# A change to a kernel

A Trainium2 kernel in raw Bass for eight cores. Each change is traced through the code before it is run; then its result is given, and at the end why.

## The inputs

From the reference program:

~~~python
kernel_name = 'mk_macaron_d2_jaxref_r4_f19e78'
~~~

The reference program's inputs, by name, type and shape, before any split over the cores:

~~~text
L0_attn_x: float32 [2, 2048, 256]
L0_attn_q_w: float32 [256, 256]
L0_attn_k_w: float32 [256, 256]
L0_attn_v_w: float32 [256, 256]
L0_attn_Wq: float32 [16, 16, 16]
L0_attn_Wk: float32 [16, 16, 16]
L0_attn_g_w: float32 [256, 256]
L0_attn_g_b: float32 [256]
L0_attn_base_decay_logits: float32 [16, 16]
L0_attn_out_w: float32 [256, 256]
L0_attn_out_b: float32 [256]
L0_attn_ln_g: float32 [256]
L0_attn_ln_b: float32 [256]
L0_ffn_Win: float32 [256, 64]
L0_ffn_bin_: float32 [64]
L0_ffn_W1: float32 [64, 16]
L0_ffn_b1: float32 [64, 16]
L0_ffn_W2: float32 [64, 16]
L0_ffn_b2: float32 [64]
L0_ffn_Wout: float32 [64, 256]
L0_ffn_bout: float32 [256]
L1_attn_Wq: float32 [256, 256]
L1_attn_Wk: float32 [256, 256]
L1_attn_Wv: float32 [256, 256]
L1_attn_Wo: float32 [256, 256]
L1_attn_bo: float32 [256]
L1_ffn_wqkv: float32 [2, 256, 1536]
L1_ffn_q_scale: float32 [2, 64]
L1_ffn_k_scale: float32 [2, 64]
L1_ffn_wo: float32 [2, 512, 256]
L1_ffn_ln_g: float32 [2, 256]
L1_ffn_ln_b: float32 [2, 256]
L1_ffn_w1: float32 [2, 256, 1364]
L1_ffn_b1: float32 [2, 1364]
L1_ffn_w2: float32 [2, 682, 256]
L1_ffn_b2: float32 [2, 256]
~~~

## The kernel

This version passes the check below. Parts that the changes do not touch are left out, as marked.

~~~python
from contextlib import ExitStack
import numpy as np
import concourse.bass as bass
from concourse import mybir
ACT = mybir.ActivationFunctionType
ALU = mybir.AluOpType
AX_X = mybir.AxisListType.X
F32 = mybir.dt.float32
BF16 = mybir.dt.bfloat16
F32R = mybir.dt.float32r
I32 = mybir.dt.int32
P = 128
NCORES = 8
BATCHES = 2
B, T, D = 1, 2048, 256
NT = B * T // P
WT = T // P
# ... lines 18 to 20 left out
NG = NT // G
EPS = 1e-5
QT = 6
QN = QT * P
# ... lines 25 to 30 left out
def pipeline(units, unroll, stages, each_step=None):
    def program(eng):
        last_lag = max(lag for lag, _ in stages)
        for n in range(units + last_lag):
            for lag, stage in stages:
                if 0 <= n - lag < units:
                    stage(n - lag, (n - lag) % unroll)
            if each_step:
                each_step(n)
    return program
def after_first(n):
    return n > 0
def wait_reuse(eng, sem, unit, depth, per=1):
    if unit >= depth:
        eng.wait_ge(sem, (unit - (depth - 1)) * per)
def wait_apart(eng, *waits):
    for sem, count in waits:
        if count > 0:
            eng.wait_ge(sem, count)
# ... lines 50 to 62 left out
    def __init__(self, sb, name, g=G):
# ... lines 64 to 69 left out
    def __init__(self, S, name="ln"):
# ... lines 71 to 74 left out
        at = (n * b.g + j) * D
# ... lines 76 to 88 left out
        at = (n * b.g + j) * D
        nc.vector.tensor_scalar(z[:, p if slot is None else slot, j, :], x[:, at:at + D], b.mean_var[:, p, j, 0:1],
                                b.rstd[:, p, j:j + 1], ALU.subtract, ALU.mult).then_inc(z_ready, 1)
class KanWeights:
    NF, MT = 64, 8
    LOADS = 6
    def __init__(self, nc, c, c_early, w):
        sb = lambda name, shape, dt=F32: c.enter_context(nc.sbuf_tensor("kan_" + name, shape, dt))
        sb_early = lambda name, shape: c_early.enter_context(nc.sbuf_tensor("kan_" + name, shape, F32))
        NF, MT = self.NF, self.MT
# ... lines 99 to 108 left out
    def load(self, eng, loaded):
        for to, src in self.copies:
            eng.dma_start(to, src).then_inc(loaded, 16)
def token_wise_kan(nc, x, ident, kan, consts, arrived=None, loaded=None, W=None, inner=None, prefetch=None):
    NF, MT = kan.NF, kan.MT
    with ExitStack() as c:
        sb = lambda name, shape, dt=F32: c.enter_context(nc.sbuf_tensor(f"ff{Sems.phases}_{name}", shape, dt))
        ps = lambda name, n: c.enter_context(nc.psum_tensor(f"ff{Sems.phases}_{name}", [P, n, 512], F32))
# ... lines 117 to 129 left out
        ps_t, ps_s, ps_b, ps_g, ps_o = ps("kan_pt", KD), ps("kan_ps", 1), ps("kan_pb", 2), ps("kan_pg", 1), ps("kan_po", 2)
        S = Sems(nc)
# ... lines 132 to 134 left out
        s_done, s_ready, split_a, split_ready = S("s_done"), S("s_ready"), S("split_a"), S("split_ready")
        spread_done, relu_done, g_halves, g_ready = S("spread_done"), S("relu_done"), S("g_done"), S("g_ready")
        out_done, x_done = S("out_done"), S("x_done")
        load = W.attention(S, 0, NG) if W else NoLoad()
# ... lines 139 to 142 left out
        with nc.Block() as block:
# ... lines 144 to 200 left out
            def _(act):
# ... lines 202 to 205 left out
                def turned(n, p):
                    wait_reuse(act, s_done, n, 2)
# ... lines 208 to 210 left out
                def s_out(n, p):
                    act.wait_ge(s_done, n + 1)
                    wait_reuse(act, split_ready, n, 2, 2)
                    nc.scalar.activation(s32[:, p, :], ps_s[:, 0, :], ACT.Identity, bias=b_in).then_inc(s_ready, 1)
                def relus(first, last):
                    def stage(n, p):
                        for j in range(first, last):
# ... lines 218 to 220 left out
                            nc.scalar.activation(h[:, j, :], ps_b[:, j % 2, :], ACT.Relu, bias=b1c[:, j:j + 1],
                                                 scale=w1c[:, j:j + 1]).then_inc(relu_done, 1)
# ... lines 223 to 226 left out
            def _(pe):
# ... lines 228 to 237 left out
                def project(n, p):
# ... lines 239 to 244 left out
                    last.then_inc(s_done, 1)
# ... lines 246 to 285 left out
class MemoryWeights:
    LOADS, SEL_LOADS = 8, 1
    def __init__(self, nc, c, w):
        sb = lambda name, shape, dt=F32: c.enter_context(nc.sbuf_tensor("mem_" + name, shape, dt))
# ... lines 290 to 303 left out
    def load(self, eng, loaded, sel_loaded):
        for to, src in self.copies:
            eng.dma_start(to, src).then_inc(loaded, 16)
        eng.dma_start(*self.sel_copy).then_inc(sel_loaded, 16)
def decay_memory(nc, x, ident, consts, w, loaded, sel_loaded):
    DH = 16
    with ExitStack() as c:
        sb = lambda name, shape, dt=F32: c.enter_context(nc.sbuf_tensor("mem_" + name, shape, dt))
# ... lines 312 to 316 left out
        with ExitStack() as c2:
            sb2 = lambda name, shape, dt=F32: c2.enter_context(nc.sbuf_tensor("mem_" + name, shape, dt))
            ps = lambda name, n: c2.enter_context(nc.psum_tensor("mem_" + name, [P, n, 512], F32))
# ... lines 320 to 336 left out
            with nc.Block() as block:
# ... lines 338 to 357 left out
                def _(act):
# ... lines 359 to 377 left out
                    def cast_sel(n, p):
                        if n == 0:
                            act.wait_ge(sel_loaded, 16)
                        some = slice(4 * n, 4 * n + 4)
                        nc.scalar.activation(w.sel[:, some, :], w.sel_f[:, some, :], ACT.Identity).then_inc(sel_cast, 1)
# ... lines 383 to 436 left out
                def _(pe):
# ... lines 438 to 477 left out
                    order = []
# ... lines 479 to 491 left out
def memory_scan(nc, q_r, k_g, v_p, decay, w):
    NC = T // GT
    UN = 4 * NC
    with ExitStack() as c:
        sb = lambda name, shape, dt=F32: c.enter_context(nc.sbuf_tensor("scan_" + name, shape, dt))
        ps = lambda name, n: c.enter_context(nc.psum_tensor("scan_" + name, [P, n, 512], F32))
# ... lines 498 to 502 left out
        S = Sems(nc)
# ... lines 504 to 582 left out
def memory_out(nc, x, consts, y, z, w):
    g, BANKS = 2, 4
    ng = NT // g
    with ExitStack() as c:
        sb = lambda name, shape, dt=F32: c.enter_context(nc.sbuf_tensor("mo_" + name, shape, dt))
# ... lines 588 to 590 left out
        ps_o = c.enter_context(nc.psum_tensor("mo_po", [P, BANKS, g * D], F32))
        S = Sems(nc)
        out_done, h_done, t2_done, x_done = (S(name) for name in ("out_done", "h_done", "t2_done", "x_done"))
        s = LnSems(S)
        with nc.Block() as block:
# ... lines 596 to 610 left out
            def _(dve):
# ... lines 612 to 625 left out
                def scale(n, p):
# ... lines 627 to 643 left out
MT = 6
# ... lines 645 to 649 left out
        self.size = size
        self.before = [sum(size[:n]) for n in range(len(size) + 1)]
# ... lines 652 to 670 left out
class LateNorm:
# ... lines 672 to 680 left out
        at = tile_at(self.first + tile)
        return self.inner[:, at:at + P], self.late[:, tile * P:(tile + 1) * P]
    def stats(self, dve, n, p):
        nc, groups = self.nc, self.groups
        dve.wait_ge(self.shifted[n], 32 * groups.size[n])
# ... lines 686 to 691 left out
    def scale(self, pool, n, p):
        ln_scale(self.nc, pool, self.ln, self.s, self.consts, n, p, self.groups.before[n + 1], self.groups.size[n])
class EnterInner:
# ... lines 695 to 706 left out
    def scale(self, pool, n, p):
# ... lines 708 to 724 left out
    own, before = n % 3, (n - 1) % 3
    return min(own, before), max(own, before), 2 if n == 0 else 0 if own < before else 1
class WeightLoad:
    COLS, RING = 512, 3
    def __init__(self, nc, S, stage, tag, matrices, steps):
        self.nc, self.stage, self.pieces = nc, stage, []
# ... lines 731 to 740 left out
    def issue(self, sp, n):
        for i, r, _, _, src in self.of_step(n):
            wait_reuse(sp, self.low_ready, i, self.RING)
            sp.dma_start(self.stage[:, r, :], src).then_inc(self.arrived[r], 16)
    def high(self, act, n):
        for i, r, high, _, _ in self.of_step(n):
            act.wait_ge(self.arrived[r], i // self.RING * 16 + 16)
# ... lines 748 to 757 left out
        self.stage = c.enter_context(nc.sbuf_tensor("lw_stage", [P, WeightLoad.RING, WeightLoad.COLS], F32))
# ... lines 759 to 770 left out
def window_attention(nc, inner, ident, consts, w, W, layer, masks, first, nt, skip, late, shifted, groups, norm):
    L_TURN, L_PROJ, L_QK, L_ATT, L_LATE = 0, 1, 2, 3, 4
# ... lines 773 to 775 left out
    with ExitStack() as c:
        sb = lambda name, shape, dt=F32: c.enter_context(nc.sbuf_tensor(tag + name, shape, dt))
# ... lines 778 to 801 left out
        ps = lambda name: c.enter_context(nc.psum_tensor(tag + name, [P, 512], F32))
        ps_qk = [ps("ps_q"), ps("ps_k")]
        ps_s = [ps("ps_s0"), ps("ps_s1")]
# ... lines 805 to 807 left out
        S = Sems(nc)
        load = W.mlp(S, layer, nt - 1)
        table_arrived = [S(f"table_in{i}") for i in range(3)]
        loaded, cleared, table_ready = S("loaded"), S("cleared"), S("table_ready")
# ... lines 812 to 817 left out
        s_done, max_done, nmx_ready, exp_done = S("s_done"), S("max_done"), S("nmx_ready"), S("exp_done")
        rsum_ready, p_turned, pT_ready = S("rsum_ready"), S("p_turned"), S("pT_ready")
        p_ready = [S("p_ready_first"), S("p_ready_second")]
        pv_done, oT_high, oT_low, wo_done, inner_done = (
# ... lines 822 to 828 left out
        with nc.Block() as block:
# ... lines 830 to 856 left out
            def _(pool):
                for part in hT:
                    nc.gpsimd.memset(part[:, 0, 1, 0:1].bitcast(F32), 0.0).then_inc(cleared, 1)
                for part in kT:
                    nc.gpsimd.memset(part[:, :, 2, :].bitcast(F32), 0.0).then_inc(cleared, 1)
                nc.gpsimd.memset(v[:, 3, :], 0.0).then_inc(cleared, 1)
# ... lines 863 to 885 left out
            def _(act):
# ... lines 887 to 894 left out
                def copy_v(n, u):
                    act.wait_ge(v_done, n + 1)
                    wait_reuse(act, pv_done, n - skip, 3, 4)
# ... lines 898 to 904 left out
                def turned_qk(n, u):
                    if n == 0:
                        act.wait_ge(cleared, 5)
                    wait_reuse(act, s_done, n - skip, 1, 2)
# ... lines 909 to 913 left out
                def exps(half):
                    def stage(n, u):
                        act.wait_ge(nmx_ready, (n - skip) * 2 + half + 1)
                        for hd in range(4 * half, 4 * half + 4):
                            nc.scalar.activation(pr[:, hd, :], pr[:, hd, :], ACT.Exp,
                                                 bias=nmx[:, u % 2, hd:hd + 1],
                                                 accum_out=sums[:, u % 2, hd:hd + 1]).then_inc(exp_done, 1)
                    return stage
                def normalise_first(n, u):
                    act.wait_ge(rsum_ready, (n - skip) * 2 + 1)
                    for hd in range(4):
                        nc.scalar.activation(pr[:, hd, :], pr[:, hd, :], ACT.Identity,
                                             scale=rsum[:, u % 2, hd:hd + 1]).then_inc(p_ready[0], 1)
                def p_out(*js):
                    def stage(n, u):
                        for j in js:
                            act.wait_ge(p_turned, (n - skip) * 4 + j + 1)
                            wait_reuse(act, pv_done, (n - skip) * 4 + j, 2)
# ... lines 932 to 934 left out
                def o_high(n, u):
                    act.wait_ge(pv_done, (n - skip) * 4 + 4)
# ... lines 937 to 944 left out
            def _(dve):
# ... lines 946 to 972 left out
                def sum_squares(n, u):
# ... lines 974 to 976 left out
                    nc.vector.reduce_sum(ss[:, u % 2, :], squares[:, :, :].rearrange("p i (h d) -> p (i h) d", h=HL),
                                         AX_X).then_inc(ss_done, 1)
# ... lines 979 to 992 left out
                def mask_max(half):
                    def stage(n, u):
# ... lines 995 to 997 left out
                        dve.wait_ge(s_done, (n - skip) * 2 + half + 1)
                        if n > skip:
                            dve.wait_ge(p_turned, (n - skip - 1) * 4 + 2 * half + 2)
                        for hd in range(4 * half, 4 * half + 4):
                            nc.vector.tensor_tensor_reduce(
                                out=pr[:, hd, :], in0=ps_s[hd % 2][:, hd // 2 % 2 * 256:hd // 2 % 2 * 256 + 256],
                                in1=mask[:, which, :], scale=1.0, scalar=-3.4e38, op0=ALU.add, op1=ALU.max,
                                accum_out=mx[:, u % 2, hd:hd + 1]).then_inc(max_done, 1)
                        dve.wait_ge(max_done, (n - skip) * 8 + 4 * half + 4)
                        some = slice(4 * half, 4 * half + 4)
# ... lines 1008 to 1010 left out
                def invert_sums(half):
                    def stage(n, u):
                        some = slice(4 * half, 4 * half + 4)
                        dve.wait_ge(exp_done, (n - skip) * 8 + 4 * half + 4)
                        nc.vector.reciprocal(rsum[:, u % 2, some], sums[:, u % 2, some]).then_inc(rsum_ready, 1)
                    return stage
                def normalise_second(n, u):
                    dve.wait_ge(rsum_ready, (n - skip) * 2 + 2)
                    for hd in range(4, 8):
                        nc.vector.tensor_scalar(pr[:, hd, :], pr[:, hd, :], rsum[:, u % 2, hd:hd + 1], None,
                                                ALU.mult).then_inc(p_ready[1], 1)
# ... lines 1022 to 1032 left out
            def _(pe):
                def turn_h(n, u):
                    if n > L_LATE + skip:
                        pe.wait_ge(inner_done, n - skip - L_LATE)
# ... lines 1037 to 1042 left out
                def project(i, out, done):
                    def stage(n, u):
                        if i == 0:
                            if n == 0:
                                pe.wait_ge(cleared, 2)
# ... lines 1048 to 1051 left out
                        if i == 2:
                            pe.wait_ge(hT_low, min(n + 2, nt) * 2)
                            wait_reuse(pe, inner_done, n - skip, L_LATE - L_PROJ + 1)
# ... lines 1055 to 1058 left out
                def turn_qk(n, u):
                    pe.wait_ge(qk_ready, n + 1)
                    wait_reuse(pe, qk_low, n, 1, 2)
                    wait_reuse(pe, max_done, n - skip, 1, 8)
# ... lines 1063 to 1067 left out
                def scores(half):
                    def stage(n, u):
                        if half == 0:
                            if n == skip:
                                pe.wait_ge(cleared, 5)
                            pe.wait_ge(qk_low, n * 2 + 2)
                        else:
                            pe.wait_ge(max_done, (n - skip) * 8 + 4)
# ... lines 1076 to 1082 left out
                        last.then_inc(s_done, 1)
                    return stage
                def turn_p(*js):
                    def stage(n, u):
                        for j in js:
                            pe.wait_ge(p_ready[j // 2], (n - skip) * 4 + j % 2 * 2 + 2)
# ... lines 1089 to 1098 left out
                def weigh(*js):
                    def stage(n, u):
                        if js[0] == 0:
                            pe.wait_ge(v_ready, n + 1)
                            wait_reuse(pe, oT_low, n - skip, 1)
                        low, high, _ = key_slots(n)
                        windows = (n, n) if n == 0 else (n, n - 1) if n % 3 == low else (n - 1, n)
                        for j in js:
                            pe.wait_ge(pT_ready, (n - skip) * 4 + j + 1)
                            for slot in range(2):
                                vs = windows[slot] % 4 if n or slot == 0 else 3
                                for e in range(2):
                                    hd = 2 * j + e
                                    last = nc.tensor.matmul(ps_o[DL * e:DL * e + DL, j * P:(j + 1) * P],
                                                            v[:, vs, hd * DL:(hd + 1) * DL], pT[:, j % 2, 2 * e + slot, :],
                                                            start=(slot == 0), stop=(slot == 1))
                            last.then_inc(pv_done, 1)
                    return stage
# ... lines 1117 to 1124 left out
                tiles([
                    (L_PROJ, project(0, ps_qk[0], q_done)), (L_ATT, scores(0)), (L_LATE, turn_p(2, 3)),
                    (L_TURN, turn_h), (L_PROJ, project(1, ps_qk[1], k_done)), (L_LATE, weigh(2, 3)),
                    (L_ATT, scores(1)), (L_PROJ, project(2, ps_hv, v_done)), (L_ATT, turn_p(0, 1)),
                    (L_LATE, times_wo), (L_QK, turn_qk), (L_ATT, weigh(0, 1))])(pe)
# ... lines 1130 to 1133 left out
        last = nc.tensor.matmul(out, lhs, rhs, start=(i == 0), stop=(i == len(pairs) - 1))
    return last
def gated_mlp(nc, inner, ident, consts, w, W, layer, following, first, groups, late, norm, finish):
    ng, g = len(groups.size), max(groups.size)
    gt, half = g * P, (g + 1) // 2
    width = lambda n: groups.size[n] * P
    HID = 682
    LAST, A_ROW = HID - (MT - 1) * P, P // 2
    RING = MT + MT // 2
    tag = f"gm{Sems.phases}_"
    with ExitStack() as c:
        sb = lambda name, shape, dt=F32: c.enter_context(nc.sbuf_tensor(tag + name, shape, dt))
        ps = lambda name, n: c.enter_context(nc.psum_tensor(tag + "ps_" + name, [P, n, 512], F32))
# ... lines 1147 to 1155 left out
        u_cut = [sb(f"u_{part}", [P, RING, gt], F32R) for part in ("high", "low")]
        ps_t, ps_g, ps_a, ps_o = ps("t", KD), ps("g", 2), ps("a", 2), ps("o", half)
        S = Sems(nc)
        cols_in = S("cols_in")
        load = W.attention(S, following, ng + 1) if following is not None else NoLoad()
# ... lines 1161 to 1165 left out
        ring = lambda n, m: (n * MT + m) % RING
        u_slot = lambda m: m % 3 if m < MT - 1 else 3
        at = lambda n, j: tile_at(first + groups.before[n] + j)
        with nc.Block() as block:
            @block.sync
            def _(sp):
# ... lines 1172 to 1178 left out
                for n in range(ng + 5):
                    load.issue(sp, n)
# ... lines 1181 to 1185 left out
            def _(pool):
                nc.gpsimd.memset(u_[:, 3, :], 1.0).then_inc(ones_set, 1)
                pipeline(ng, 2, [(0, lambda n, p: norm.scale(pool, n, p) if n else None)])(pool)
            @block.vector
            def _(dve):
# ... lines 1191 to 1199 left out
                def normalise(n, p):
                    wait_reuse(dve, z_turned, n, 2)
                    dve.wait_ge(norm.s.rstd, n + 1)
                    for j in range(groups.size[n]):
# ... lines 1204 to 1231 left out
                def residual(n, p):
                    for j in range(groups.halves[n]):
                        dve.wait_ge(out_done, groups.halves_before[n] + j + 1)
                        many = min(2, groups.size[n] - 2 * j) * D
                        here = inner[:, at(n, 2 * j):at(n, 2 * j) + many]
                        nc.vector.tensor_tensor(here, ps_o[:, j, 0:many], here, ALU.add).then_inc(inner_done, 1)
                def add_half(n, p):
# ... lines 1239 to 1241 left out
                    nc.vector.scalar_tensor_tensor(xs, inner[:, at(n, 0):at(n, 0) + groups.size[n] * D], 0.5, xs, ALU.mult,
                                                   ALU.add).then_inc(added, 1)
                pipeline(ng, 2, [(1, normalise), (2, gate(0, MT // 2)), (1, cut_z), (0, stats),
                                 (2, gate(MT // 2, MT)), (3, residual)] + ([(4, add_half)] if finish else []),
                         lambda n: load.low(dve, n - 1))(dve)
            @block.scalar
            def _(act):
                act.wait_ge(cols_in, 16)
                nc.scalar.activation(gelu_table[:, :], consts[:, 0, 0:1], ACT.Gelu)
                def turned(n, p):
# ... lines 1252 to 1254 left out
                    for k in range(KD):
                        nc.scalar.activation(zT[:, k, 0:width(n)], ps_t[:, k, 0:width(n)], ACT.Identity, scale=cols[:, k:k + 1],
# ... lines 1257 to 1260 left out
                def gelus(first, last):
                    def stage(n, p):
                        for m in range(first, last + 1):
# ... lines 1264 to 1272 left out
                            if m > first:
                                act.wait_ge(u_ready, n * MT + m)
                                if n * MT + m - 1 >= RING:
                                    act.wait_ge(out_done, groups.halves_before[(n * MT + m - 1 - RING) // MT + 1])
# ... lines 1277 to 1279 left out
                pipeline(ng, 2, [(2, gelus(0, MT // 2)), (1, turned), (2, gelus(MT // 2, MT))],
                         lambda n: load.high(act, n - 1))(act)
            @block.tensor
            def _(pe):
                def turn(n, p):
                    wait_reuse(pe, zT_ready, n, 1, KD)
                    pe.wait_ge(z_ready, 2 * groups.before[n + 1])
                    turn_group(nc, ps_t, z, ident, p, groups.size[n]).then_inc(z_turned, 1)
# ... lines 1288 to 1302 left out
                def outwards(n, p):
# ... lines 1304 to 1306 left out
                    for t in range(groups.size[n]):
# ... lines 1308 to 1310 left out
                        if t % 2 == 1 or t == groups.size[n] - 1:
                            last.then_inc(out_done, 1)
                pipeline(ng, 2, [(2, hidden(0, MT // 2)), (1, turn), (3, outwards), (2, hidden(MT // 2, MT))])(pe)
        S.close()
HF, DF = 16, 16
NU = B * HF
CUTS = 2
PAIR_ROWS = ((0, 2), (1, 1))
DEPTH_S = DF * sum(many for _, many in PAIR_ROWS)
UPPER = P // 2
class FullWeights:
    def __init__(self, nc, c):
        self.wo = c.enter_context(nc.sbuf_tensor("full_wo", [P, KD, D], F32))
        self.bo = c.enter_context(nc.sbuf_tensor("full_bo", [P, D], F32))
def attention_inputs(nc, x, x_own, ident, consts, w, q_parts, k_parts, v_all, x_dram, x_stored, own, full, wo_in):
    rows_own, rows_dram = own
    tiles = [G] * NG + [QG] * (QT // QG)
    units = len(tiles)
    before = [sum(tiles[:u]) for u in range(units + 1)]
# ... lines 1330 to 1332 left out
    PAIRS = NT // 2
    with ExitStack() as c:
        sb = lambda name, shape, dt=F32: c.enter_context(nc.sbuf_tensor("ai_" + name, shape, dt))
        ps = lambda name, n: c.enter_context(nc.psum_tensor("ai_ps_" + name, [P, n, 512], F32))
# ... lines 1337 to 1342 left out
        S = Sems(nc)
# ... lines 1344 to 1352 left out
        with nc.Block() as block:
            @block.sync
            def _(sp):
# ... lines 1356 to 1366 left out
                pipeline(units, 2, [(0, store)])(sp)
# ... lines 1368 to 1371 left out
            def _(pool):
                def scale(u, p):
                    ln_scale(nc, pool, ln, s, consts, u, p, before[u + 1], tiles[u])
                def gather(u, p):
# ... lines 1376 to 1378 left out
                    for t in range(2 * u, min(2 * u + 2, QT)):
# ... lines 1380 to 1382 left out
                pipeline(units, 2, [(0, scale), (0, gather)])(pool)
            @block.scalar
            def _(act):
# ... lines 1386 to 1397 left out
                def v_out(pair):
                    to_v = v_all[:, :].rearrange("p (h t d) -> p t h d", h=HF, t=WT)
                    act.wait_ge(v_done, pair + 1)
                    for j in range(2):
                        nc.scalar.activation(to_v[:, 2 * pair + j, :, :],
                                             ps_v[:, pair % 2, j * D:(j + 1) * D].rearrange("p (h d) -> p h d", h=HF),
                                             ACT.Identity).then_inc(v_ready, 1)
                pipeline(units, 2, [(1, turned), (2, tops), (2, early_pair(v_out))])(act)
                for pair in range(EARLY, PAIRS):
                    v_out(pair)
            @block.vector
            def _(dve):
                def statistics(u, p):
                    if u == NG:
                        dve.wait_ge(gathered, 16 * QT)
# ... lines 1413 to 1423 left out
                def cut(u, p):
                    for m in range(2):
                        at = u * 2 + m
                        dve.wait_ge(top_ready, at + 1)
                        top, low = (parts[:, p, m, i, 0:width(u)] for i in range(CUTS))
                        nc.vector.tensor_tensor(low, ps_q[:, 2 * p + m, 0:width(u)], top,
                                                ALU.subtract).then_inc(low_ready, 1)
                pipeline(units, 2, [(1, normalise), (0, statistics), (3, cut)])(dve)
            @block.tensor
            def _(pe):
# ... lines 1434 to 1446 left out
                                                    wp[:, k, 1 if is_key(u) else 0, m * P:(m + 1) * P],
                                                    zT[:, k, first_col(u):first_col(u) + width(u)],
                                                    start=(k == 0), stop=(k == KD - 1))
                        last.then_inc(qk_done, 1)
                def v_products(pair):
                    if pair >= 2:
                        pe.wait_ge(v_ready, (pair - 1) * 2)
                    for j in range(2):
                        for k in range(KD):
                            last = nc.tensor.matmul(ps_v[:, pair % 2, j * D:(j + 1) * D],
                                                    zT[:, k, (2 * pair + j) * P:(2 * pair + j + 1) * P], wp[:, k, 2, :],
                                                    start=(k == 0), stop=(k == KD - 1))
                    last.then_inc(v_done, 1)
                pipeline(units, 2, [(1, turn), (2, products), (2, early_pair(v_products))])(pe)
                for pair in range(EARLY, PAIRS):
                    v_products(pair)
        S.close()
EARLY = 4
def early_pair(each):
    def stage(u, p):
        if 2 <= u < 2 + EARLY:
            each(u - 2)
    return stage
def attention_heads(nc, ident, q_parts, k_parts, v_all, o_all):
# ... lines 1471 to 1488 stand in the diff
        num = sb("num", [P, QH])
# ... lines 1490 to 1497 stand in the diff
        cleared, va_ready, m_done, max_done = (S(y) for y in ("cleared", "va_ready", "m_done", "max_done"))
        top_ready = S("top_ready")
        m2_high, m2_low, m2T_ready, m_placed = S("m2_high"), S("m2_low"), S("m2T_ready"), S("m_placed")
# ... lines 1501 to 1507 stand in the diff
                def load(n, u, at, arrived):
                    for part, many in PAIR_ROWS:
                        rows = slice(at, at + DF * many)
                        sp.dma_start(k_st[rows, u, :], k_parts[n, 0:many, :, :].rearrange("i d t -> (i d) t")).then_inc(
                            arrived, 16)
                        sp.dma_start(q_st[rows, u, :], q_parts[n, part, :, :].unsqueeze(0).to_broadcast(
# ... lines 1514 to 1525 stand in the diff
                    for a in range(4):
                        sp.dma_start(q_st[DEPTH_S:DEPTH_S + CUTS, u, :].rearrange(
                            "p (t a j) -> p t a j", t=QT, a=4)[:, :, a, :],
                            m2T[32 * a:32 * a + CUTS, :, :]).then_inc(m_placed, 16)
                pipeline(NU, 2, [(2, load_exp), (0, load_max), (2, place_max)])(sp)
            @block.gpsimd
            def _(pool):
                for i, (area, value) in enumerate(((m2[:, :, :].bitcast(F32), 0.0), (k_st[32:64, :, :], 1.0), (va[:, :, :, :], 1.0))):
                    if i:
                        pool.wait_ge(cleared, i)
                    nc.gpsimd.memset(area, value).then_inc(cleared, 1)
                pool.wait_ge(cleared, 3)
                def copy_v(n, u):
                    wait_apart(pool, (pv_done, (n - 1) * (WT // 2)))
                    nc.gpsimd.tensor_copy(va[:, u, :, 0:DF], v_all[:, n * (WT * DF):(n + 1) * (WT * DF)].rearrange(
                        "p (t d) -> p t d", t=WT)).then_inc(va_ready, 1)
                def finish_eps(n, u):
                    pool.wait_ge(sum_done, n + 1)
                    nc.gpsimd.tensor_scalar(den[:, 0, :, :], o_sum[:, :, :, DF], 1e-8, None, ALU.add).then_inc(den_step, 1)
                def finish(n, u):
                    pool.wait_ge(den_step, n * 2 + 2)
                    to = o_all[:, :].rearrange("p (c j r) -> p j c r", c=2, j=3)[:, :, :, n * DF:(n + 1) * DF]
                    nc.gpsimd.tensor_tensor(to, o_sum[:, :, :, 0:DF], den[:, 1, :, :].unsqueeze(3).to_broadcast([P, 3, 2, DF]),
                                            ALU.mult).then_inc(o_done, 1)
                pipeline(NU, 2, [(L_EXP, copy_v), (L_OUT, finish_eps), (L_OUT, finish)])(pool)
# ... lines 1551 to 1574 stand in the diff
                def finish_sum(n, u):
                    dve.wait_ge(num_turned, n + 1)
                    wait_reuse(dve, o_done, n, 1)
                    nc.vector.tensor_copy(o_odd[:, :, :, :], turned[:, :, 1, :, 0:DF + 1]).then_inc(odd_done, 1)
                    dve.wait_ge(odd_done, n + 1)
                    nc.vector.tensor_tensor(o_sum[:, :, :, :], turned[:, :, 0, :, 0:DF + 1], o_odd[:, :, :, :],
                                            ALU.add).then_inc(sum_done, 1)
                def finish_inverse(n, u):
                    dve.wait_ge(den_step, n * 2 + 1)
                    nc.vector.reciprocal(den[:, 1, :, :], den[:, 0, :, :]).then_inc(den_step, 1)
# ... lines 1585 to 1599 stand in the diff
                    dve.wait_ge(m2_high, n + 1)
                    nc.vector.scalar_tensor_tensor(m2[:, :, 1], mtop[:, u, :], -1.0, m2[:, :, 0], ALU.mult,
                                                   ALU.subtract).then_inc(m2_low, 1)
                def turn_max(n, u):
                    dve.wait_ge(m2_low, n + 1)
# ... lines 1605 to 1613 stand in the diff
                    t, ch = divmod(i, KC)
# ... lines 1615 to 1640 stand in the diff
                    def stage(n, u):
# ... lines 1642 to 1653 stand in the diff
                def turn_out(n, u):
                    pe.wait_ge(num_ready, n + 1)
                    for j in range(3):
# ... lines 1657 to 1672 stand in the diff
    with ExitStack() as c:
        sb = lambda name, shape, dt=F32: c.enter_context(nc.sbuf_tensor("ao_" + name, shape, dt))
        ps = lambda name, n: c.enter_context(nc.psum_tensor("ao_ps_" + name, [P, n, 512], F32))
        wo, bo = full.wo, full.bo
        oT = sb("oT", [P, 2, KD, 2 * P])
        out = sb("out", [P, 4, 2 * D])
        ps_t, ps_o = ps("t", 2 * KD), ps("o", 2 * B)
        S = Sems(nc)
        enter = EnterInner(nc, sb, S, x, inner, consts, 2)
        keep = sb("keep", [P, 1])
        keep_in = S("keep_in")
        o_turned, oT_ready, out_done, out_ready, x_done = (
            S(y) for y in ("o_turned", "oT_ready", "out_done", "out_ready", "x_done"))
        with nc.Block() as block:
            @block.sync
            def _(sp):
                sp.dma_start(keep[:, :], keep_first).then_inc(keep_in, 16)
            @block.gpsimd
            def _(pool):
                enter.clear()
                pipeline(QT // 2, 2, [(0, lambda n, p: enter.scale(pool, n, p))])(pool)
            @block.tensor
            def _(pe):
                pe.wait_ge(wo_in, 32)
                def turn(n, p):
# ... lines 1698 to 1714 left out
                pipeline((QT // 2), 2, [(1, project), (0, turn)])(pe)
            @block.scalar
            def _(act):
# ... lines 1718 to 1722 left out
                pipeline((QT // 2), 2, [(0, turned), (1, lambda n, p: enter.apply(act, n, p))])(act)
            @block.vector
            def _(dve):
                dve.wait_ge(wo_in, 32)
                def add(n, p):
# ... lines 1728 to 1734 left out
                    for b in range(B):
                        xs = x[:, (b * WT + n * 2) * D:(b * WT + n * 2 + 2) * D]
# ... lines 1737 to 1741 left out
                pipeline(QT // 2, 2, [(0, add), (0, enter_stats)])(dve)
# ... lines 1743 to 1747 left out
def build(nc, ins, out):
    Sems.phases = 0
    x_stored, out_stored = nc.alloc_semaphore("x_stored"), nc.alloc_semaphore("out_stored")
    with ExitStack() as c:
        rows_own = c.enter_context(nc.sbuf_tensor("rows_own", [P, QT], I32))
        ident = c.enter_context(nc.sbuf_tensor("identity", [P, P], F32))
        consts = c.enter_context(nc.sbuf_tensor("consts", [P, 3, 16], F32))
        x = c.enter_context(nc.sbuf_tensor("x_tiles", [P, NT * D], F32))
# ... lines 1756 to 1758 left out
        q_parts = nc.dram_tensor("q_parts", [NU, CUTS, DF, QN], F32).ap()
        k_parts = nc.dram_tensor("k_parts", [NU, CUTS, DF, T], F32).ap()
        c_memory = c.enter_context(ExitStack())
        kan = KanWeights(nc, c, c_memory, of("k_"))
        memory = MemoryWeights(nc, c_memory, of("m_"))
        S_memory, S = Sems(nc), Sems(nc)
# ... lines 1765 to 1767 left out
        with nc.Block() as block:
# ... lines 1769 to 1776 left out
            def _(act):
                kan.load(act, kan_loaded)
# ... lines 1779 to 1783 left out
        token_wise_kan(nc, x, ident, kan, consts, arrived, kan_loaded,
                       prefetch=lambda sp: memory.load(sp, memory_loaded, sel_loaded))
# ... lines 1786 to 1789 left out
        W = LocalWeights(nc, c, of("l_"))
        inner = c.enter_context(nc.sbuf_tensor("inner", [P, (NT + 1) * D], F32))
# ... lines 1792 to 1794 left out
        x_own = c.enter_context(nc.sbuf_tensor("x_own", [P, QT * D], F32))
        with ExitStack() as c_full:
            o_all = c_full.enter_context(nc.sbuf_tensor("o_all", [P, QT * D], F32))
            v_all = c_full.enter_context(nc.sbuf_tensor("v_all", [P, NU * WT * DF], F32))
# ... lines 1799 to 1806 left out
        local_transformer(nc, x_own, inner, ident, consts, {**of("l_"), "table": ins["l_table_own"]}, W,
                          [ins["l_mask_own"], ins["l_mask"]], QT, HALO_TILES, OWN_GROUPS, rows(out), out_stored, False)
# ... lines 1809 to 1856 left out
    last = 5 * P
# ... lines 1858 to 1876 left out
def rotary_table(first, tiles):
# ... lines 1878 to 1885 left out
    scale = base[None, :] ** power[:, None]
    scale = np.concatenate([scale, scale], 1)
    sign = np.where(np.arange(64) < 32, -1, 1).astype(f)
    cos, sin = np.cos(angle), np.sin(angle) * sign
    table = np.stack([np.stack([f(8) * cos * scale, cos / scale], 1), np.stack([f(8) * sin * scale, sin / scale], 1)], 1)
# ... lines 1891 to 1895 left out
    own, before = np.where(j <= i, 0, far), np.where(j >= i, 0, far)
# ... lines 1897 to 1901 left out
def shares():
    halo = 2 * (P + 2)
    per_batch = NCORES // BATCHES
    starts = [0] + [OUT_TILES * P + k * (QN - halo) for k in range(per_batch - 1)]
    ends = starts[1:] + [T]
    firsts = [-HALO_TILES * P] + [min(start - halo, T - QN) for start in starts[1:]]
    assert all(end - first <= QN for first, end in zip(firsts, ends))
# ... lines 1909 to 1917 left out
def own_arrays(x, batch, first):
    rows_own = np.maximum(first + np.arange(QN, dtype=np.int32), 0).reshape(QT, P).T
    return {"x": x[batch], "rows_own": rows_own, "l_table_own": rotary_table(first, QT),
            "l_mask_own": window_mask("none before" if first < 0 else "before"),
            "keep_first": np.full((P, 1), 0 if first < 0 else 1, np.float32)}
def kernel(**inputs):
# ... lines 1924 to 1929 left out
    for batch, first, _, _ in shares():
        own = {**shared, **own_arrays(inputs["L0_attn_x"], batch, first)}
        in_maps.append({f"in_{name}_dram": np.ascontiguousarray(a) for name, a in own.items()})
# ... lines 1933 to 1936 left out
    r = run_bass_kernel_spmd(nc, in_maps, core_ids=list(range(NCORES)))
# ... lines 1938 to 1940 left out
~~~

## The check

Each version is built for the chip and then run in the instruction-level simulator with its race detector on. The run must end, and the outputs must be finite and agree with the reference within bounds. A version can fail by a data race, a semaphore race, a deadlock, NaN or inf, wrong values, a read of memory that it has not written, or a refusal by the build. The simulator fills memory that was never written with NaN and refuses most reads of bytes that still belong to an earlier tile. The race detector takes semaphore waits and drains, with what follows from them, as order. Queue order serves between TensorE's matmuls and transposes, except in the row-tile case below; on another engine it does not order a compute instruction's write after an earlier compute instruction's read, whatever the distance. It also counts as data races, when nothing orders them, two engines on one PSUM bank and 32-partition quadrant, reads included; two matmuls from different row tiles of one tiling mode into one bank and quadrant; and two Pool instructions in which different Q7 cores both read or both write the same 16 partitions, the cores being counted from each operand's start partition. A wait on an engine's compute instruction covers its earlier compute instructions. Most reads of SBUF or PSUM bytes last written under another tensor's name are refused, padding included.

## Change 1, to the kernel above

~~~diff
--- before.py
+++ after.py
@@ -1471,18 +1471,16 @@
     COLS = 512
     KC = T // COLS
     QH = QN // 2
-    NM, PAIRS = QT * KC, QT * KC // 2
-    NX = WT * QN // COLS
+    NM = QT * KC
     PM = 8
-    RING = PM * QN // COLS
     EXP_ROWS, MAX_ROWS = slice(0, DEPTH_S + CUTS), slice(UPPER, UPPER + DEPTH_S)
     with ExitStack() as c:
         sb = lambda name, shape, dt=F32: c.enter_context(nc.sbuf_tensor("ah_" + name, shape, dt))
         q_st = sb("q_st", [P, 2, QN])
         k_st = sb("k_st", [P, 2, T])
         va = sb("va", [P, 2, WT, 32])
-        pm = sb("pm", [P, PM * QN])
-        mpart = sb("mpart", [P, 2, QT, KC // 2])
+        pm = sb("pm", [P, PM, QN])
+        mpart = sb("mpart", [P, 2, QT, KC])
         mtop = sb("mtop", [P, 2, QT])
         m2 = sb("m2", [P, QT, 32], F32R)
         m2T = sb("m2T", [P, QT, 32])
@@ -1490,8 +1488,8 @@
         o_sum = sb("o_sum", [P, 3, 2, DF + 1])
         o_odd = sb("o_odd", [P, 3, 2, DF + 1])
         den = sb("den", [P, 2, 3, 2])
-        ps_m = [c.enter_context(nc.psum_tensor(f"ah_ps_m{i}", [P, 2, COLS], F32)) for i in range(2)]
-        ps_s = [c.enter_context(nc.psum_tensor(f"ah_ps_s{i}", [P, COLS], F32)) for i in range(3)]
+        ps_m = [c.enter_context(nc.psum_tensor(f"ah_ps_m{i}", [P, COLS], F32)) for i in range(3)]
+        ps_s = [c.enter_context(nc.psum_tensor(f"ah_ps_s{i}", [P, 2, COLS], F32)) for i in range(2)]
         ps_o = c.enter_context(nc.psum_tensor("ah_ps_o", [P, COLS], F32))
         S = Sems(nc)
         max_in, exp_in = [S(f"max_in{i}") for i in range(2)], [S(f"exp_in{i}") for i in range(2)]
@@ -1501,7 +1499,7 @@
         s_done, p_ready, pv_done, num_ready = (S(y) for y in ("s_done", "p_ready", "pv_done", "num_ready"))
         num_turned, odd_done, sum_done, den_step, o_done = S("num_turned"), S("odd_done"), S("sum_done"), S("den_step"), S("o_done")
         L_MAX, L_PLACE, L_EXP, L_LATE, L_OUT = 0, 1, 1, 2, 2
-        LATE = 9
+        LATE = 6
         with nc.Block() as block:
             @block.sync
             def _(sp):
@@ -1514,12 +1512,12 @@
                             [many, DF, QN])).then_inc(arrived, 16)
                         at += DF * many
                 def load_max(n, u):
+                    wait_reuse(sp, m_done, n, 2, NM)
+                    load(n, u, UPPER, max_in[u])
+                def load_exp(n, u):
                     if n == 0:
                         sp.wait_ge(cleared, 3)
-                    wait_reuse(sp, m_done, n, 2, PAIRS)
-                    load(n, u, UPPER, max_in[u])
-                def load_exp(n, u):
-                    wait_reuse(sp, s_done, n, 2, NX)
+                    wait_reuse(sp, s_done, n, 2, WT)
                     load(n, u, 0, exp_in[u])
                 def place_max(n, u):
                     sp.wait_ge(m2T_ready, n + 1)
@@ -1551,24 +1549,26 @@
             @block.scalar
             def _(act):
                 def max_high(n, u):
+                    if n == 0:
+                        act.wait_ge(cleared, 3)
                     act.wait_ge(top_ready, n + 1)
                     wait_reuse(act, m2T_ready, n, 1)
                     nc.scalar.activation(m2[:, :, 0], mtop[:, u, :], ACT.Identity, scale=-1.0).then_inc(m2_high, 1)
                 def exps(first, last):
                     def stage(n, u):
                         for i in range(first, last):
-                            act.wait_ge(s_done, n * NX + i + 1)
-                            wait_apart(act, (pv_done, (n * NX + i - RING) // 3 + 1))
-                            nc.scalar.activation(pm[:, i % RING * COLS:(i % RING + 1) * COLS], ps_s[i % 3][:, :], ACT.Exp,
-                                                 scale=DF ** -0.5).then_inc(p_ready, 1)
+                            act.wait_ge(s_done, n * WT + i + 1)
+                            wait_apart(act, (pv_done, (n * WT + i - PM) // 2 + 1))
+                            nc.scalar.activation(pm[:, i % PM, :].rearrange("p (a t) -> p a t", a=2),
+                                                 ps_s[i % 2][:, :, 0:QH], ACT.Exp, scale=DF ** -0.5).then_inc(p_ready, 1)
                     return stage
                 def numerators(n, u):
                     act.wait_ge(pv_done, (n + 1) * (WT // 2))
                     wait_reuse(act, num_turned, n, 1)
                     nc.scalar.activation(num[:, :], ps_o[:, 0:QH], ACT.Identity).then_inc(num_ready, 1)
-                pipeline(NU, 2, [(L_LATE, exps(NX - LATE, NX - LATE + 1)), (L_PLACE, max_high),
-                                 (L_LATE, exps(NX - LATE + 1, NX)), (L_EXP, exps(0, 3)), (L_OUT, numerators),
-                                 (L_EXP, exps(3, NX - LATE))])(act)
+                pipeline(NU, 2, [(L_LATE, exps(WT - LATE, WT - LATE + 1)), (L_PLACE, max_high),
+                                 (L_LATE, exps(WT - LATE + 1, WT)), (L_EXP, exps(0, 2)), (L_OUT, numerators),
+                                 (L_EXP, exps(2, WT - LATE))])(act)
             @block.vector
             def _(dve):
                 turned = ps_o[:, 0:QH].rearrange("p (j e c r) -> p j e c r", j=3, e=2, c=2)
@@ -1585,15 +1585,13 @@
                 def maxima(first, last):
                     def stage(n, u):
                         for i in range(first, last):
-                            dve.wait_ge(m_done, n * PAIRS + i + 1)
+                            dve.wait_ge(m_done, n * NM + i + 1)
                             if i == 0:
                                 wait_reuse(dve, top_ready, n, 2)
-                            nc.vector.reduce_max(mpart[:, u, i // 2, i % 2:i % 2 + 1],
-                                                 ps_m[i % 2][:, :, :].rearrange("p a k -> p (a k)"),
-                                                 AX_X).then_inc(max_done, 1)
+                            nc.vector.reduce_max(mpart[:, u, i // KC, i % KC:i % KC + 1], ps_m[i % 3][:, :], AX_X).then_inc(max_done, 1)
                     return stage
                 def top(n, u):
-                    dve.wait_ge(max_done, n * PAIRS + PAIRS)
+                    dve.wait_ge(max_done, n * NM + NM)
                     wait_reuse(dve, m2_low, n, 2)
                     nc.vector.reduce_max(mtop[:, u, :], mpart[:, u, :, :], AX_X).then_inc(top_ready, 1)
                 def max_low(n, u):
@@ -1605,9 +1603,9 @@
                     wait_reuse(dve, m_placed, n, 1, 4 * 16)
                     nc.vector.transpose(m2T[:, :, :].rearrange("p t j -> p (t j)"),
                                         m2[:, :, :].rearrange("p t j -> p (t j)").bitcast(F32)).then_inc(m2T_ready, 1)
-                pipeline(NU, 2, [(L_MAX, maxima(0, 1)), (L_PLACE, max_low), (L_PLACE, turn_max), (L_MAX, maxima(1, 7)),
-                                 (L_OUT, finish_sum), (L_MAX, maxima(7, 9)), (L_OUT, finish_inverse),
-                                 (L_MAX, maxima(9, PAIRS)), (L_MAX, top)])(dve)
+                pipeline(NU, 2, [(L_MAX, maxima(0, 2)), (L_PLACE, max_low), (L_PLACE, turn_max), (L_MAX, maxima(2, 14)),
+                                 (L_OUT, finish_sum), (L_MAX, maxima(14, 18)), (L_OUT, finish_inverse),
+                                 (L_MAX, maxima(18, NM)), (L_MAX, top)])(dve)
             @block.tensor
             def _(pe):
                 def for_max(i):
@@ -1615,26 +1613,20 @@
                     def stage(n, u):
                         if i == 0:
                             pe.wait_ge(max_in[u], (n // 2 + 1) * 16 * 2 * len(PAIR_ROWS))
-                        if i % 2 == 0:
-                            wait_reuse(pe, max_done, n * PAIRS + i // 2, 2)
-                        mm = nc.tensor.matmul(ps_m[i // 2 % 2][:, i % 2, :], q_st[MAX_ROWS, u, t * P:(t + 1) * P].bitcast(F32R),
-                                              k_st[MAX_ROWS, u, ch * COLS:(ch + 1) * COLS].bitcast(F32R), start=True, stop=True)
-                        if i % 2 == 1:
-                            mm.then_inc(m_done, 1)
-                    return stage
-                def for_exp(i):
+                        wait_reuse(pe, max_done, n * NM + i, 3)
+                        nc.tensor.matmul(ps_m[i % 3][:, :], q_st[MAX_ROWS, u, t * P:(t + 1) * P].bitcast(F32R),
+                                         k_st[MAX_ROWS, u, ch * COLS:(ch + 1) * COLS].bitcast(F32R), start=True,
+                                         stop=True).then_inc(m_done, 1)
+                    return stage
+                def for_exp(t):
                     def stage(n, u):
-                        if i == 0:
+                        if t == 0:
                             pe.wait_ge(exp_in[u], (n // 2 + 1) * 16 * 2 * len(PAIR_ROWS))
                             pe.wait_ge(m_placed, (n + 1) * 4 * 16)
-                        wait_reuse(pe, p_ready, n * NX + i, 3)
-                        at = 0
-                        while at < COLS:
-                            t, q = divmod(i * COLS + at, QN)
-                            size = min(COLS - at, QN - q)
-                            last = nc.tensor.matmul(ps_s[i % 3][:, at:at + size], k_st[EXP_ROWS, u, t * P:(t + 1) * P].bitcast(F32R),
-                                                    q_st[EXP_ROWS, u, q:q + size].bitcast(F32R), start=True, stop=True)
-                            at += size
+                        wait_reuse(pe, p_ready, n * WT + t, 2)
+                        for a in range(2):
+                            last = nc.tensor.matmul(ps_s[t % 2][:, a, 0:QH], k_st[EXP_ROWS, u, t * P:(t + 1) * P].bitcast(F32R),
+                                                    q_st[EXP_ROWS, u, a * QH:(a + 1) * QH].bitcast(F32R), start=True, stop=True)
                         last.then_inc(s_done, 1)
                     return stage
                 def weigh(pair):
@@ -1642,12 +1634,12 @@
                         if pair == 0:
                             pe.wait_ge(va_ready, n + 1)
                             wait_reuse(pe, sum_done, n, 1)
-                        pe.wait_ge(p_ready, n * NX + 3 * pair + 3)
+                        pe.wait_ge(p_ready, n * WT + 2 * pair + 2)
                         for t in (2 * pair, 2 * pair + 1):
                             for a in range(2):
                                 at = 32 * (2 * (t % 2) + a)
                                 last = nc.tensor.matmul(ps_o[at:at + 32, 0:QH], va[:, u, t, :],
-                                                        pm[:, t % PM * QN + a * QH:t % PM * QN + (a + 1) * QH],
+                                                        pm[:, t % PM, a * QH:(a + 1) * QH],
                                                         start=(pair == 0), stop=(pair == WT // 2 - 1))
                         last.then_inc(pv_done, 1)
                     return stage
@@ -1657,16 +1649,18 @@
                         last = nc.tensor.transpose(ps_o[:, j * P:(j + 1) * P], num[:, j * P:(j + 1) * P], ident[:, :])
                     last.then_inc(num_turned, 1)
                 order = []
-                for j in range(NX):
-                    i = (j - LATE) % NX
+                for j in range(WT):
+                    t = (j - LATE) % WT
                     lag = L_EXP if j >= LATE else L_LATE
-                    order += [(lag, for_exp(i)), (L_MAX, for_max(j))]
-                    if i >= 8 and i % 3 == 2:
-                        order.append((lag, weigh((i - 8) // 3)))
-                    if i in (1, 2):
-                        order.append((L_OUT, weigh(WT // 2 - 3 + i)))
-                    if i == 4:
+                    some = list(range(j * NM // WT, (j + 1) * NM // WT))
+                    order += [(lag, for_exp(t)), (L_MAX, for_max(some[0]))]
+                    if t in (0, 1):
+                        order.append((L_OUT, weigh(WT // 2 - 2 + t)))
+                    if t == 2:
                         order.append((L_OUT, turn_out))
+                    if t >= 4 and t % 2 == 0:
+                        order.append((lag, weigh(t // 2 - 2)))
+                    order += [(L_MAX, for_max(i)) for i in some[1:]]
                 pipeline(NU, 2, order)(pe)
         S.close()
 def attention_out(nc, x, inner, ident, consts, full, wo_in, o_all, keep_first):
~~~

### Trace

1. The diff, hunk by hunk.
 - Constants: `NX`, `PAIRS`, `RING` go; `NM = QT * KC` = 24 stays. `pm` becomes [P, 8, 768], `mpart` [P, 2, 6, 4].
 - PSUM: `ps_m` is three tensors of [P, 512], `ps_s` two of [P, 2, 512].
 - `LATE` goes from 9 to 6.
 - SP: the `cleared` wait moves from `load_max` to `load_exp`; reuse counts become NM and WT.
 - ACT: `max_high` gains a `cleared` wait; `exps` handles one key tile (two halves of 384) per unit; the stage list is new.
 - DVE: `maxima` handles 24 single banks; the stage list is new.
 - PE: `for_max`, `for_exp`, `weigh` waits and the order loop are rewritten.

2. Space and shapes. QN = 768, QH = 384, WT = 16, KC = 4. `pm` keeps 6144 floats, and `mpart` grows from 24 to 48 floats, 96 bytes. PSUM is 3 + 2·2 + 1 = 8 banks, as against 4 + 3 + 1 before. Each exp matmul writes 384 fp32 columns at the start of one bank. The activation reads [P, 2, 384] over two banks, its output is the same shape, and the Trainium skill allows one instruction to read several PSUM banks.

3. Does any removed name survive? `load_max`, `load_exp`, `exps`, `maxima`, `weigh` and `order` all use the new names. `PAIRS` in `attention_inputs` is that function's own.

4. Can the first `load_max` collide with the memsets? The load starts at UPPER = 64 and covers 32 + 16 rows, 64 to 111. The memset is `k_st[32:64, :, :]`; the others are `m2` and `va`. Partitions are disjoint. `load_exp` writes rows 0 to 47, which overlap, and it holds `sp.wait_ge(cleared, 3)` at n = 0. Later SP work follows in program order behind that wait.

5. Who protects `m2`? Its first writer, `max_high`, waits `cleared` 3. `max_low` waits `m2_high`, and `turn_max` waits `m2_low`, so the transposed zero columns are also ordered behind the memset. The ones rows 48 and 49 of `k_st` reach PE through `exp_in`, whose DMA was issued after `cleared`. `va` reaches PE through `va_ready` from Pool, which waits `cleared` 3 itself.

6. `ps_m` reuse. Unit g = 24n + i uses bank i % 3, and 24 % 3 = 0 keeps g % 3 equal. `wait_reuse(pe, max_done, g, 3)` waits g − 2, which is the reduction of g − 3 done: g = 3 waits 1, g = 24 (bank 0, last used by 21) waits 22. DVE waits `m_done` g + 1. `mpart[:, u, i // 4, i % 4]` fills 6 × 4, and `top` waits 24n + 24. For n = 2 `maxima` waits `top_ready` 1, so slot 0 of `mpart` was consumed.

7. `ps_s` reuse. Unit g = 16n + t uses pair g % 2; `wait_reuse(pe, p_ready, g, 2)` waits g − 1, so exp g − 2 is done. Both halves precede `last.then_inc(s_done, 1)`, and ACT waits g + 1. MATMULs complete in order, so both halves are covered. Max operands sit on rows 64 to 111 and exp operands on rows 0 to 49: different row tiles, but always different banks.

8. `pm` reuse. Exp g writes slot g % 8, last read by weigh pair (g − 8) // 2, counted as `(g - PM) // 2 + 1`. g = 7 gives 0, no wait; g = 8 gives 1; g = 9 gives 1; g = 16 gives 5 (pair 4 holds tiles 8, 9); g = 255 gives 124 (pair index 123, tiles 246, 247). `weigh` waits `16n + 2·pair + 2`, which covers both its tiles.

9. PE order for step s. t = (j − 6) % 16.
 - j = 0..5 gives exps 10..15 of unit s − 2, with weigh 3, 4, 5 at j = 0, 2, 4.
 - j = 6, 7 gives exps 0, 1 of s − 1, with weigh 6, 7 of s − 2; j = 8 gives exp 2 and `turn_out` of s − 2.
 - j = 10, 12, 14 gives exps 4, 6, 8 with weigh 0, 1, 2 of s − 1.
 Every pair 0..7 appears once, in order. The max slices are 0; 1,2; 3; 4,5; …; 22,23: all 24. `turn_out` precedes the next unit's `start`.

10. Is there a cycle between PE and ACT? ACT in step s runs exp 10, `max_high`, exps 11 to 15, exps 0 and 1, numerators, then exps 2 to 9.
 - PE exp 13 needs exp 11, which is behind `max_high(s − 1)`; that needs `top_ready`, made from step s − 1 maxima already issued.
 - Exp 15 needs pair 3, issued at j = 0. Exps 0 and 1 need pair 4 (j = 2).
 - Numerators need exp 1 (j = 7) and weigh 7 (j = 7), both ahead of `turn_out` at j = 8. PE exp 2 at j = 8 needs only exp 0.
 - Exp 2 needs pair 5, exp 4 pair 6, exp 6 pair 7, exp 8 pair 0 (j = 10, while exp 8 itself is at j = 14). PE exp 9 needs exp 7. No cycle.

11. PE and DVE. DVE runs maxima 0, 1, then `max_low` and `turn_max` of s − 1, maxima 2..13, `finish_sum` of s − 2, maxima 14..17, `finish_inverse`, and 18..23.
 - PE may issue max 3 and 4 only after reductions 0 and 1; max 5, at j = 3, needs reduction 2, behind `turn_max`. That needs `max_high`, which needs only ACT's exp 10 (PE j = 0).
 - `turn_max(n)` also waits for the previous placement, which SP issues at its step n + 1 without depending on the current PE step.
 - Reduction 13 needs max 13, at j = 9, after `turn_out`. Before weigh 0 at j = 10 PE issues max 15, needing reduction 12, which is before `finish_sum`. `finish_sum` needs `num_turned` from j = 8. Weigh 0 then receives `sum_done`.
 - `finish_inverse` needs Pool's `finish_eps`, which needs only `sum_done`; Pool's earlier `copy_v(s − 1)` needs `pv_done` (s − 2)·8, units up to s − 3. All close.

12. PE and SP. Exp 0 of unit n, at PE step n + 1, needs `exp_in` and 64(n + 1) placements. SP step n + 2 runs `load_exp(n)`, waiting `s_done` (n − 1)·16, finished at j = 5 of PE step n; then `load_max(n + 2)`, waiting `m_done` 24(n + 1), finished in PE step n; then `place_max(n)`, waiting `m2T_ready`, whose chain was closed in step 11. PE is not required past j = 3 of step n + 1. Slots are safe: `load_max(2)` waits for all 24 max matmuls of unit 0, and `load_exp(2)` waits 16.

13. `ps_o` sharing. Numerators read after `pv_done` 8(n + 1), PE turns after `num_ready`, DVE reads after `num_turned`, and PE rewrites after `sum_done`. No two engines overlap on that bank. `max_high` and `max_low` both read `mtop`; `top` waits `m2_low`, which itself follows `m2_high`.

14. Values: `pm` holds the same flat (tile, query) layout, the score operands and scale are unchanged, and the maximum covers the same 2048 keys. All counters are raised by one engine, or by DMAs waited at full counts. The riskiest access is the exp write to `pm` slot i % 8, closed by `(pv_done, (n * WT + i - PM) // 2 + 1)`; the riskiest relaxation is the early `load_max`, closed for `k_st` by the disjoint rows 64 to 111 and for `m2` by the `cleared` wait in `max_high`. The forecast is a pass.

Verdict before the run: it passes the check (chance of passing: 94 in 100).

### Result

The version passed the check. It also gave the right result on a Trainium2 chip.

## Why change 1 passed

A near version failed with a data race:

~~~text
RaceCondition: Single-core race (core 0)
WRITE(ah_m2) without proper synchronization with prior op WRITE(ah_m2) which is Pool instruction #393, but this WRITE is only synchronized with Pool instructions through #392.
Prior Instruction I-16591 :  PL Memset out=[dt.float32@ah_m2_set:[[192, 128], [1, 192]]] mode=Const constant=0  update:S[cleared_16]++1
Current Instruction I-16694 : ACT Activation wait:S[top_ready_16]>=1 out=[dt.float32r@ah_m2_set:[[192, 128], [32, 6]]] in=[dt.float32@ah_mtop_set:[[12, 128], [1, 6]], 0, -1, 0] func=ActivationFunctionType.Identity  update:S[m2_high_16]++1
~~~

From that version to this one:

~~~diff
--- before.py
+++ after.py
@@ -1550,4 +1550,6 @@
             def _(act):
                 def max_high(n, u):
+                    if n == 0:
+                        act.wait_ge(cleared, 3)
                     act.wait_ge(top_ready, n + 1)
                     wait_reuse(act, m2T_ready, n, 1)
~~~

The riskiest edit moves `sp.wait_ge(cleared, 3)` from `load_max` to `load_exp`. Before the change that wait also protected `m2`, indirectly. The chain ran from `cleared` through the load and `max_in` to the max matmuls, `m_done`, the reductions, `top_ready` and `max_high`.

With the wait moved, the early loads touch only partitions 64 to 111. That is safe for `k_st[32:64, :, :]`, but `top_ready` no longer implies that Pool has cleared `m2`. The new lines in `max_high`, `if n == 0:` and `act.wait_ge(cleared, 3)`, order it directly. `max_low` and `turn_max` inherit the order through `m2_high` and `m2_low`.

The near version lacks only those two lines. Its message names the pair: the Pool Memset I-16591 on `ah_m2`, and the ACT Activation I-16694, whose printed wait is `top_ready_16` >= 1. ACT was synchronized with Pool only through #392, while the memset is #393. The deciding rule comes from that message and the check: two engines' writes to the same bytes need a semaphore path.

The resized rings also close. `ps_m` waits for the reduction three units back, `ps_s` for the exp two back, and `pm` for the pair that read its slot.

The trace in hindsight. Step 5 decided it: it found the `cleared` wait in `max_high` and followed it to the zero columns.

- Step 5, "Its first writer, `max_high`": Pool's memset writes `m2` first, and `max_high` is the next writer.
- Step 11, "which needs only ACT's exp 10": `max_high` also waits `top_ready` n + 1 and, through `wait_reuse`, `m2T_ready`.
- Step 14, "All counters are raised by one engine": `den_step` is raised by Pool in `finish_eps` and by DVE in `finish_inverse`. The waits 2n + 1 and 2n + 2 make them alternate.

The other counts recount correctly. The passing run settles the deadlock doubts of steps 10 to 12 for the simulator, and the chip run gave the right result.

To carry over. When a wait on an initialising memset moves to a later load, check every buffer that the old wait protected through a chain of semaphores, not only the one being loaded, and find the new path from the memset to its next writer.
